# A change to a kernel

A Trainium2 kernel in raw Bass. Each change is traced through the code before it is run; then its result is given, and at the end why.

## The inputs

From the reference program:

~~~python
kernel_name = 'mk_seq_preln_d2_jaxref_r8_9f075a'
~~~

The reference program's inputs, by name, type and shape:

~~~text
L0_attn_x: float32 [1, 1024, 512]
L0_attn_Wqkv: float32 [512, 384]
L0_attn_bqkv: float32 [384]
L0_attn_Wo: float32 [128, 512]
L0_attn_bo: float32 [512]
L0_ffn_w1: float32 [1792, 512]
L0_ffn_mean_w1: float32 [1792, 512]
L0_ffn_w2: float32 [512, 1792]
L0_ffn_mean_w2: float32 [512, 1792]
L0_ffn_w3: float32 [1792, 512]
L0_ffn_mean_w3: float32 [1792, 512]
L1_attn_q_a_w: float32 [512, 192]
L1_attn_q_a_norm_w: float32 [192]
L1_attn_q_b_w: float32 [192, 6144]
L1_attn_kv_a_w: float32 [512, 128]
L1_attn_kv_a_norm_w: float32 [64]
L1_attn_kv_b_w: float32 [64, 8192]
L1_attn_o_w: float32 [4096, 512]
L1_attn_idx_wq_w: float32 [512, 2048]
L1_attn_idx_wk_w: float32 [512, 128]
L1_attn_idx_weights_w: float32 [512, 16]
L1_ffn_lora_A: float32 [8, 16, 512]
L1_ffn_lora_B: float32 [8, 512, 16]
L1_ffn_W: float32 [512, 512]
L1_ffn_bias: float32 [512]
L1_ffn_lora_weights: float32 [8]
~~~

## The kernel

This version passes the check below. Parts that the changes do not touch are left out, as marked.

~~~python
from contextlib import ExitStack
import numpy as np
import concourse.bass as bass
from concourse import mybir
F32 = mybir.dt.float32
F32R = mybir.dt.float32r
BF16 = mybir.dt.bfloat16
I8 = mybir.dt.int8
ALU = mybir.AluOpType
ACT = mybir.ActivationFunctionType
AXX = mybir.AxisListType.X
P = 128
S = 1024
HID = 512
NT = S // P
NK = HID // P
D0 = 128
INTER = 1792
NI = INTER // P
# ... lines 20 to 22 left out
IDXH, IDXD, TOPK = 16, 128, 128
PAIRS = HEADS // 2
LATW = QR + KR + ROPE + IDXH
LORA_N, LORA_R, LORA_SCALE = 8, 16, 2.0
EPS = 1e-5
BIG = 1.0e30
FUTURE = -3.0e38
TAKEN = -3.3e38
WCHUNKS = 2 * NI + 16
ROW_FREE = 9
RING = []
for _c in range(WCHUNKS):
    _slot = _c % 3 if _c < ROW_FREE else (_c - ROW_FREE) % 4
    _users = [_n for _n in range(_c) if RING[_n][0] == _slot]
    RING.append((_slot, _users[-1] if _users else None, len(_users)))
DOWN_CHUNKS = {0: 2, 1: 3, 2: 3, 3: 3, 4: 3, 5: 2}
W2_FROM = NI // 2
TRI = [P * (t * (t + 1) // 2) for t in range(NT + 1)]
INDEX_TILES = ((1, 2, 3), (4, 5), (6, 7))
INDEX_COLS = ((P, 512), (512, 768), (768, 1024))
STEPS = 3 * IDXH
PAIR_AT = {24: 0, 28: 1, 32: 2, 34: 3, 37: 4, 39: 5, 42: 6, 44: 7}
LATER = len(PAIR_AT)
TAIL_ORDER = [(_step[0], int(_step[1:])) for _step in
              "P8 P9 A0 P10 L0 P11 A1 P12 L1 P13 A2 P14 L2 P15 A3 L3".split()]
ROTATE_AFTER = {10: 0, 12: 1, 14: 2, 15: 3}
ROTATE_ROUND = {3: 0, 5: 1, 7: 2, 9: 3}
# ... lines 50 to 57 stand in the diff
    T20 T21 S2+ C0+ S3+ T22 T23 Q2+ C1+ T0+ Q3+ S4+ V3 T1+ S5+ S6+ C2+ S7+ T2+ T3+ C3+ Y0 T4+ Y1 T5+ Y2 S8+ T6+
    T7+ S9+ Y3"""
ACT_ORDER = """T10 T11 V0 T12 R0+ S11 S12 S13 T13 V1 T14 T15 S14 T16 T17 S15 T18 V2 T19 R1+ T20 T21 S0+ S1+ T22 W0 T23 S2+
    S3+ T0+ V3 T1+ R2+ W1 S4+ S5+ T2+ S6+ T3+ S7+ T4+ R3+ T5+ T6+ S8+ T7+ S9+ T8+ S10+ T9+"""
POOL_ORDER = """S8 S9 G0+ S10 S11 S12 R0+ G1+ S13 S14 S15 R1+ S0+ S1+ W0 S2+ G2+ S3+ W1 G3+ S4+ S5+ R2+ S6+ R3+ S7+"""
def steps(order, period):
    for step in order.split():
        ahead = step.endswith("+")
        pair = period + ahead
        if 0 <= pair < PAIRS and (pair or step[0] not in "QGR"):
            yield step[0], int(step[1:-1] if ahead else step[1:]), pair
Q_BANKS = (7, 7, 7, 3)
FINAL_BANKS = (7, 4, 5, 6)
Y_BANKS = (7, 6, 3, 6)
LAST_BANKS = (0, 2, 4, 5)
DOWN_FIRST = (7, 4, 5, 6, 0, 2, 1, 3)
NORM_ORDER = "T0 T1 T2 L0 T3 L1 L2 T4 T5 L3 T6 L4 T7 L5 L6 L7"
NORM_EVICT = "T0 T1 T2 L0 T3 L1 R T4 L2 T5 L3 T6 L4 T7 L5 L6 L7"
GROUPS = []
for _i in range(16):
    GROUPS.append([])
    for _c in range(1 if _i % NT < 4 else 2):
        GROUPS[_i].append((_c, sum(map(len, GROUPS))))
NG = sum(map(len, GROUPS))
GROUP = [(_i, _c, min(4, _i % NT + 1 - 4 * _c)) for _i in range(16) for _c, _g in GROUPS[_i]]
def build(nc, x_in, wqkv, bqkv, wo, bo, w1, m1, w2, m2, w3, m3, qa, qan, qb, kva, kvan, kvb, ow,
          iwq, iwk, iww, lA, lB, lW, lbias, lcoef, cos_q, sin_q, cos_k, sin_k, out,
          wq_d, wuvo_d, wfin_d):
    ctx = ExitStack()
    with ctx:
        def sem(name):
            return ctx.enter_context(nc.semaphore(name))
        def sbin(scope, name, shape, dt=F32):
            return scope.enter_context(nc.sbuf_tensor(name, shape, dt))
        def sb(name, shape, dt=F32):
            return sbin(ctx, name, shape, dt)
        x = sb("x", [P, NT * HID])
        xn_h = sb("xn_h", [P, NK, S], F32R)
        xn_l = sb("xn_l", [P, NK, S], F32R)
        ident = sb("ident", [P, P])
        ones = sb("ones", [P, P])
        stats = sb("stats", [P, NT * 6])
        mv = sb("mv", [P, NT, 2])
        rs_var = sb("rs_var", [P, 16])
        rs_sqrt = sb("rs_sqrt", [P, 16])
        rs_out = sb("rs_out", [P, 16])
        rs_tmp = sb("rs_tmp", [P, 16])
        table = sb("table", [P, 4])
        row_bc = sb("row_bc", [P, HID])
        n_scope = ExitStack()
        xn_t = sbin(n_scope, "xn_t", [P, 2, HID])
        n_scope.close()
        oT = sb("oT", [P, 2, HID], F32R)
        ps = ctx.enter_context(nc.psum_tensor("ps", [P, 8, 512], F32))
        pTx_h = xn_h[:].rearrange("p k s -> p (k s)").rearrange("p (b q) -> p b q", q=512)
        pTx_l = xn_l[:].rearrange("p k s -> p (k s)").rearrange("p (b q) -> p b q", q=512)
        w_scope = ExitStack()
        base = [sbin(w_scope, f"base{m}", [P, NI * 512]) for m in range(3)]
        sgn = [sbin(w_scope, f"sgn{m}", [P, NI * 512], I8) for m in range(3)]
        absum = sbin(w_scope, "absum", [P, WCHUNKS])
        coef = sbin(w_scope, "coef", [P, 3])
        a_scope = ExitStack()
        qkT_h = sbin(a_scope, "qkT_h", [P, 2, S], F32R)
        qkT_l = sbin(a_scope, "qkT_l", [P, 2, S], F32R)
        v_h = sbin(a_scope, "v_h", [P, NT, D0], F32R)
        v_l = sbin(a_scope, "v_l", [P, NT, D0], F32R)
        bq_col = sbin(a_scope, "bq_col", [P, 2])
        bv_bc = sbin(a_scope, "bv_bc", [P, D0])
        wo_h = sbin(a_scope, "wo_h", [P, HID], F32R)
        wo_l = sbin(a_scope, "wo_l", [P, HID], F32R)
        sm0 = sbin(a_scope, "sm0", [P, 4 * NT])
        wring = sbin(a_scope, "wring", [P, 3, 512])
        q_scope = ExitStack()
        wqkv_h = sbin(q_scope, "wqkv_h", [P, NK, 3 * D0], F32R)
        wqkv_l = sbin(q_scope, "wqkv_l", [P, NK, 3 * D0], F32R)
        q_scope.close()
        p0 = sbin(a_scope, "p0", [P, 3, S])
        a_scope.close()
        f_scope = ExitStack()
        weff = sbin(f_scope, "weff", [P, 3, 512])
        wc = sbin(f_scope, "wc", [P, 2, 2, 2, 512], F32R)
        wc_h, wc_l = wc[:, :, 0], wc[:, :, 1]
        w2_h = sbin(f_scope, "w2_h", [P, 2, 512], F32R)
        w2_l = sbin(f_scope, "w2_l", [P, 2, 512], F32R)
        hT_h = sbin(f_scope, "hT_h", [P, 2, S], F32R)
        hT_l = sbin(f_scope, "hT_l", [P, 2, S], F32R)
        f_scope.close()
        xn1 = p0[:, 0:2, :].rearrange("p a s -> p (a s)").rearrange("p (t n) -> p t n", t=4)
        weff2 = (weff[:, 2, :], p0[:, 2, 0:512])
        w_scope.close()
        l_scope = ExitStack()
        latT_h = sbin(l_scope, "latT_h", [P, 3, S], F32R)
        latT_l = sbin(l_scope, "latT_l", [P, 2, S], F32R)
        v3 = sbin(l_scope, "v3", [P, NT, 3 * KR], F32R)
        mbias = sbin(l_scope, "mbias", [P, TRI[NT]], BF16)
        cosq = sbin(l_scope, "cosq", [P, S])
        sinq = sbin(l_scope, "sinq", [P, S])
        i_scope = ExitStack()
        iw = sbin(i_scope, "iw", [P, NT, IDXH])
        ikT_h = sbin(i_scope, "ikT_h", [P, S], F32R)
        ikT_l = sbin(i_scope, "ikT_l", [P, S], F32R)
        iq_f = sbin(i_scope, "iq_f", [P, 2, 384])
        iqT_h = sbin(i_scope, "iqT_h", [P, 2, 384], F32R)
        iqT_l = sbin(i_scope, "iqT_l", [P, 2, 384], F32R)
        iwq_raw = sbin(i_scope, "iwq_raw", [P, 3, NK, IDXD])
        iwq_h = sbin(i_scope, "iwq_h", [P, 2, NK, IDXD], F32R)
# ... lines 164 to 166 left out
        t_scope = ExitStack()
# ... lines 168 to 177 left out
        t_scope.close()
        r_scope = ExitStack()
        qb_raw = sbin(r_scope, "qb_raw", [P, 2, 2, 2 * QKD])
        kvb_raw = sbin(r_scope, "kvb_raw", [KR, 2, 512])
        ow_raw = (sbin(r_scope, "ow_raw", [P, 2, HID])[:], xn_t[:])
        qbT = sbin(r_scope, "qbT", [P, 2, QR])
        kvbT = sbin(r_scope, "kvbT", [P, 4, KR])
        pr_out = sbin(r_scope, "pr_out", [P, 2, 512 + HID])
        pr_hl = sbin(r_scope, "pr_hl", [P, 2, 512 + HID], F32R)
        lA_sb = sbin(r_scope, "lA_sb", [P, HID])
        lB_sb = sbin(r_scope, "lB_sb", [P, NK, P])
        lBT = sbin(r_scope, "lBT", [P, HID])
        lc_col = sbin(r_scope, "lc_col", [P, 1])
        lc2_col = sbin(r_scope, "lc2_col", [P, 1])
        lW_sb = sbin(r_scope, "lW_sb", [P, NK, HID])
        wf = sbin(r_scope, "wf", [P, HID])
        wf_h = sbin(r_scope, "wf_h", [P, NK, HID], F32R)
# ... lines 195 to 197 left out
        r_scope.close()
        i_scope.close()
        h_scope = ExitStack()
# ... lines 201 to 205 left out
        wuvo_h = sbin(h_scope, "wuvo_h", [P, 2, HID], F32R)
        wuvo_l = sbin(h_scope, "wuvo_l", [P, 2, HID], F32R)
# ... lines 208 to 218 left out
        h_scope.close()
        l_scope.close()
        def sems(prefix, names):
            return [sem(prefix + n) for n in names.split()]
        ld_x, ld_a, ld_l, ld_e = sems("ld_", "x a l e")
# ... lines 224 to 228 left out
        at_w, at_proj, at_q, at_qkv, at_v = sems("at_", "w proj q qkv v")
        at_s, at_max, at_exp, at_tr, at_hi, at_lo = sems("at_", "s max exp tr hi lo")
# ... lines 231 to 236 left out
        lt_ld, lt_w, lt_mm, lt_ev, lt_norm, lt_tr, lt_hi, lt_lo = sems("lt_", "ld w mm ev norm tr hi lo")
# ... lines 238 to 252 left out
        def reach(e, signal, count):
            if count > 0:
                e.wait_ge(signal, count)
# ... lines 256 to 260 left out
        def mm3(pe, dst, lh, ll, rh, rl, start, stop):
            pe.matmul(dst, lh, rl, start=start, stop=False)
            pe.matmul(dst, ll, rh, start=False, stop=False)
            return pe.matmul(dst, lh, rh, start=False, stop=stop)
        def tile(t):
            return slice(t * P, (t + 1) * P)
        def xt(t):
            return x[:, t * HID:(t + 1) * HID]
# ... lines 269 to 288 left out
        def wt_chunk(chunk):
            m = min(chunk // NI, 2)
            return m, chunk - NI * m, 512 if m < 2 else 448
# ... lines 292 to 294 left out
        def w2_chunk(g):
            return base[2][:].rearrange("p (c n) -> p c n", c=NK)[:, :, tile(g)]
        def norm_buf(l, t):
            return xn1[:, t % 4, :] if l == 1 else xn_t[:, t % 2, :]
        def norm_bank(l, t):
            return ps[:, t % 2 if l != 1 else t if t < 4 else 6 + t % 2, :]
        def h_chunk(g, half):
            return base[half][:, g * 512:(g + 1) * 512]
        def row(v, n, parts=P):
            return v.rearrange("(a n) -> a n", a=1).broadcast_to([parts, n])
        @block.sync
        def _(sp):
            for t in range(NT):
                sp.dma_start(xt(t), x_in[0, tile(t), :]).then_inc(ld_x, 16)
            sp.dma_start(base[2][:, 0:NK * 3 * D0].rearrange("p (k n) -> p k n", k=NK),
                         wqkv.rearrange("(k p) n -> p k n", p=P)).then_inc(ld_a, 16)
            sp.dma_start(base[2][:, 2048:2048 + HID], wo).then_inc(ld_a, 16)
            with nc.allow_non_contiguous_dma(reason="a small bias column"):
                sp.dma_start(bq_col[:], bqkv[0:2 * D0].rearrange("(a p) -> p a", p=P)).then_inc(ld_a, 16)
            sp.dma_start(bv_bc[:], row(bqkv[2 * D0:3 * D0], D0)).then_inc(ld_a, 16)
            sp.dma_start(row_bc[:], row(bo, HID)).then_inc(ld_a, 16)
            pairs = ((w1, m1), (w3, m3), (w2, m2))
            for chunk in range(WCHUNKS):
                m, s, width = wt_chunk(chunk)
                rows, mrows = (a.rearrange("(c p) n -> p c n", p=P) for a in pairs[m])
                dst = base[m][:, s * width:(s + 1) * width]
                slot = ring(chunk)
                if m < 2:
                    ws, ms = rows[:, s, :], mrows[:, s, :]
                else:
# ... lines 325 to 331 stand in the diff
                elif number == 3:
                    sp.wait_ge(row_free, 1)
                sp.dma_start(dst, ms).then_inc(ld_w[number], 16)
                sp.dma_start(slot, ws).then_inc(ld_w[number], 16)
            sp.wait_ge(ff_up, 2 * NI)
            for a, w, src in ((0, QR, qa), (QR, KR + ROPE, kva), (QR + KR + ROPE, IDXH, iww)):
                sp.dma_start(wlat_raw[:, :, a:a + w], src.rearrange("(k p) n -> p k n", p=P)).then_inc(lt_ld, 16)
            sp.wait_ge(ff_y, NT)
            sp.dma_start(iwq_raw[:, 2], iwk.rearrange("(k p) n -> p k n", p=P)).then_inc(ik_ld, 16)
            def load_index(step):
                if step == 2:
                    sp.wait_ge(ik_w, 1)
                elif step > 2:
                    sp.wait_ge(ix_w, step - 2)
                sp.dma_start(iwq_raw[:, step % 3],
                             iwq.rearrange("(k p) n -> p k n", p=P)[:, :, ds(step % IDXH * IDXD, IDXD)])\
                    .then_inc(ix_slot[step % 3], 16)
            load_index(0)
            load_index(1)
            sp.dma_start(norm_bc[:, 0:QR], row(qan, QR)).then_inc(ld_l, 16)
            sp.dma_start(norm_bc[:, QR:QR + KR], row(kvan, KR)).then_inc(ld_l, 16)
            sp.dma_start(cosk[:], cos_k).then_inc(ld_l, 16)
            sp.dma_start(sink[:], sin_k).then_inc(ld_l, 16)
            sp.dma_start(cosq[:], cos_q).then_inc(ld_l, 16)
            sp.dma_start(sinq[:], sin_q).then_inc(ld_l, 16)
            def load_pair(j):
# ... lines 358 to 436 left out
            sp.dma_start(row_bc[:], row(lbias, HID)).then_inc(ld_e, 16)
# ... lines 438 to 443 left out
        def _(pool):
# ... lines 445 to 447 left out
            pool.affine_select(out=ident[:], in_=ident[:], compare_op=ALU.not_equal, fill=1.0, base=0,
                               pattern=[[-1, P]], channel_multiplier=1)
            pool.drain().then_inc(consts, 1)
            for chunk in range(WCHUNKS):
# ... lines 452 to 454 left out
                pool.tensor_tensor(slot, slot, base[m][:, s * width:(s + 1) * width], ALU.subtract).then_inc(wt_d, 1)
# ... lines 456 to 465 left out
            pool.affine_select(out=mbias[:, 0:P], in_=mbias[:, 0:P], compare_op=ALU.is_ge, fill=BIG, base=0,
# ... lines 467 to 471 left out
            def drop_later(phase):
                pool.wait_ge(ix_acc, (48, 80, 112)[phase])
                for t in INDEX_TILES[phase]:
                    d = acc[:, TRI[t] - P + t * P:TRI[t] + t * P]
                    pool.affine_select(out=d, in_=d, compare_op=ALU.is_ge, fill=FUTURE, base=0,
# ... lines 477 to 482 left out
            def lat_rotate(o):
# ... lines 484 to 488 left out
                pool.tensor_tensor(kt[:, :, o, 0, :], rope_t[:, 0], rope_t[:, 1], ALU.add if o else ALU.subtract)\
# ... lines 490 to 538 left out
            def rotate_add(p, i):
                pool.wait_ge(hd_rc, 4 * p + i + 1)
                pool.tensor_tensor(rop[:, i % 2, 0, :], rop[:, i % 2, 0, :], rop[:, i % 2, 1, :], ALU.add)\
# ... lines 542 to 548 left out
            for kind, i in TAIL_ORDER:
                if kind == "P":
                    split_pair(i)
                elif kind == "A":
# ... lines 553 to 559 left out
            def head_period(period):
                for kind, i, p in steps(POOL_ORDER, period):
                    if kind == "S":
                        w = (i % NT + 1) * P
                        pool.wait_ge(hd_rec, 8 * p + i // 2 + 1)
                        pool.tensor_scalar(pm[:, i % 4, 0:w], pm[:, i % 4, 0:w], smx[:, 32 + i:33 + i], 0.0,
                                           ALU.mult, ALU.add).then_inc(hd_p, 1)
                    elif kind == "G":
                        rotate_add(p, i)
                    elif kind == "R":
# ... lines 570 to 578 left out
            pool.wait_ge(ld_e, 48)
            for t in range(NT):
                pool.wait_ge(ln_xn, NT * 3 + t + 1)
                pool.tensor_tensor(xt(t), xt(t), row_bc[:], ALU.add).then_inc(en_bias, 1)
        @block.scalar
        def _(act):
            COPY = ACT.Copy
            def sqrt(k, n, first=0):
                c = slice(first, first + n)
                act.wait_ge(rs_v, k + 1)
                act.activation(rs_sqrt[:, c], rs_var[:, c], ACT.Sqrt).then_inc(rs_s, 1)
            def norm_hi(l, t):
                act.wait_ge(ln_tr, NT * l + t + 1)
                act.activation(xn_h[:, :, tile(t)], norm_bank(l, t).rearrange("p (k s) -> p k s", k=NK),
                               COPY).then_inc(ln_hi, 1)
            chunks = list(range(WCHUNKS))
            def weight_chunk():
                chunk = chunks.pop(0)
                m, s, width = wt_chunk(chunk)
                slot = ring(chunk)
                act.wait_ge(wt_d, chunk + 1)
                act.activation(sgn[m][:, s * width:(s + 1) * width], slot, ACT.Sign)
                act.drain()
                act.activation(slot, slot, ACT.Abs, accum_out=absum[:, chunk:chunk + 1])
                act.drain().then_inc(wt_abs, 1)
            sqrt(0, NT)
            for t in range(NT):
# ... lines 606 to 619 stand in the diff
                act.activation(wc_h[:, g % 2, k, :], ps[:, 4 + k, :], COPY).then_inc(ff_hi, 1)
            def weight_down(g):
# ... lines 622 to 642 stand in the diff
                        sqrt(1, 4)
                        weight_hi(0, 0)
# ... lines 645 to 652 stand in the diff
            act.activation(table[:, 1:2], ones[:, 0:1], ACT.Silu)
            for t in range(4, NT):
                norm_hi(1, t)
            def gate_silu(g, half):
                act.wait_ge(ff_gate, 2 * g + half + 1)
                reach(act, ff_mul, 2 * (g - 1) + half + 1)
                act.activation(xn_t[:, half, :], ps[:, half, :], ACT.Silu).then_inc(ff_silu, 1)
            def down_hi(g):
                reach(act, fd_mm, g - 1)
                act.wait_ge(ff_w2, g + 1)
                act.activation(w2_h[:, g % 2, :].rearrange("p (c n) -> p c n", c=NK), w2_chunk(g), COPY)\
                    .then_inc(fd_whi, 1)
                for half in range(2):
                    act.wait_ge(ff_mul, 2 * g + half + 1)
                    act.activation(hT_h[:, g % 2, 512 * half:512 * half + 512], h_chunk(g, half), COPY)\
                        .then_inc(fd_hhi, 1)
            for g in range(NI):
                if g + 1 < NI:
                    weight_hi(g + 1, 0)
                gate_silu(g, 0)
                gate_silu(g, 1)
                if g + 1 < NI:
                    weight_hi(g + 1, 1)
                for _ in range(DOWN_CHUNKS.get(g, 0)):
                    weight_chunk()
                if g >= W2_FROM:
                    weight_down(2 * (g - W2_FROM))
                    weight_down(2 * (g - W2_FROM) + 1)
            down_hi(0)
            for g in range(1, NI):
# ... lines 683 to 691 left out
            for step in NORM_EVICT.split():
                t = int(step[1:] or 0)
                if step[0] == "T":
                    act.wait_ge(ln_tr, NT * 2 + t + 1)
                    act.activation(xn_h[:, :, tile(t)], ps[:, t % 2, :].rearrange("p (k s) -> p k s", k=NK),
# ... lines 697 to 792 left out
            def head_period(period):
                for kind, i, p in steps(ACT_ORDER, period):
                    if kind == "S":
# ... lines 796 to 799 left out
                    elif kind == "T":
# ... lines 801 to 806 left out
                    elif kind == "V":
# ... lines 808 to 812 left out
                    elif kind == "W":
# ... lines 814 to 825 left out
        def _(dve):
# ... lines 827 to 829 left out
            def newton(k, n, first=0):
# ... lines 831 to 839 left out
                dve.tensor_scalar(q, q, -0.5, 1.5, ALU.mult, ALU.add)
# ... lines 841 to 843 left out
            def split(hi, lo, src):
                dve.tensor_copy(hi, src)
                dve.drain()
                return dve.tensor_tensor(lo, src, f(hi), ALU.subtract)
            def norm_stats(l, k):
                for t in range(NT if l == 0 else 0):
                    dve.wait_ge(ld_x, 16 * NT)
                    dve.bn_stats(stats[:, 6 * t:6 * t + 6], xt(t))
                dve.drain()
                for t in range(NT):
                    dve.bn_aggr(mv[:, t, :], stats[:, 6 * t:6 * t + 6])
                dve.drain()
                dve.tensor_scalar(rs_var[:, 0:NT], mv[:, :, 1], EPS, None, ALU.add)
                rsqrt(k, NT)
            def norm_lo(l, t):
                dve.wait_ge(ln_hi, NT * l + t + 1)
                dve.tensor_tensor(xn_l[:, :, tile(t)], norm_bank(l, t).rearrange("p (k s) -> p k s", k=NK),
                                  f(xn_h[:, :, tile(t)]), ALU.subtract).then_inc(ln_lo, 1)
            def norm_scale(l, t):
                if t >= (4 if l == 1 else 2):
                    dve.wait_ge(ln_tr, NT * l + t - (3 if l == 1 else 1))
                dve.tensor_scalar(norm_buf(l, t), xt(t), mv[:, t, 0:1], rs_out[:, t:t + 1],
                                  ALU.subtract, ALU.mult).then_inc(ln_xn, 1)
            def half_norm(k, first):
                dve.drain()
                for t in range(first, first + 4):
                    dve.bn_aggr(mv[:, t, :], stats[:, 6 * t:6 * t + 6])
# ... lines 871 to 889 stand in the diff
            dve.drain().then_inc(row_free, 1)
            for u in range(4):
                m, n = divmod(u, 2)
                c = slice(512 * n, 512 * n + 512)
# ... lines 894 to 904 stand in the diff
            def means(m, a, b):
                dve.tensor_reduce(coef[:, m:m + 1], ps[:, 7, a:b], AXX, ALU.add)
                dve.drain()
                dve.tensor_scalar(coef[:, m:m + 1], coef[:, m:m + 1], 1.0 / (INTER * HID), None, ALU.mult)
                dve.drain()
            def effective(s, k):
                dve.scalar_tensor_tensor(weff[:, k, :], sgn[k][:, ds(s * 512, 512)], coef[:, k:k + 1],
                                         base[k][:, ds(s * 512, 512)], ALU.mult, ALU.add).then_inc(ff_we, 1)
            def effective_down(s):
                reach(dve, ff_tr2, s - 1)
                sg, bs, dst = (a.rearrange("p (c n) -> p c n", c=NK) for a in (sgn[2][:], base[2][:], weff2[s % 2]))
                dve.scalar_tensor_tensor(dst, sg[:, :, ds(s * P, P)], coef[:, 2:3], bs[:, :, ds(s * P, P)],
                                         ALU.mult, ALU.add).then_inc(ff_we2, 1)
            def weight_lo(g, k):
                dve.wait_ge(ff_hi, 2 * g + k + 1)
                dve.tensor_tensor(wc_l[:, g % 2, k, :], ps[:, 4 + k, :], f(wc_h[:, g % 2, k, :]),
                                  ALU.subtract).then_inc(ff_lo, 1)
# ... lines 922 to 928 stand in the diff
                    effective(0, 0)
                    means(1, NI, 2 * NI)
                    effective(0, 1)
                    half_norm(1, 0)
                    for t in range(4):
                        norm_scale(1, t)
                    weight_lo(0, 0)
                    weight_lo(0, 1)
                if kind == "S":
                    dve.wait_ge(at_s, i + 1)
                    dve.tensor_reduce(sm0[:, i:i + 1], two_banks(2 * (i % 2)), AXX, ALU.max)
                    dve.drain()
                    dve.tensor_scalar(sm0[:, NT + i:NT + i + 1], sm0[:, i:i + 1], -float(D0) ** -0.5, None, ALU.mult)\
                        .then_inc(at_max, 1)
                elif kind == "T":
                    for c in range(2):
                        dve.wait_ge(at_hi, 2 * i + c + 1)
                        dst = (slice(None), slice(4 * c, 4 * c + 4), tile(i % 4))
                        dve.tensor_tensor(pTx_l[dst], ps[:, 4 + c, :].rearrange("p (k s) -> p k s", k=4),
                                          f(pTx_h[dst]), ALU.subtract).then_inc(at_lo, 1)
                elif kind == "O":
                    dve.wait_ge(at_ohi, i + 1)
                    dve.tensor_tensor(oT[:, 1, :], ps[:, 6, :], f(oT[:, 0, :]), ALU.subtract).then_inc(at_ot, 1)
                    dve.reciprocal(sm0[:, 3 * NT + 4 * i:3 * NT + 4 * i + 4], sm0[:, 2 * NT + 4 * i:2 * NT + 4 * i + 4])
                    dve.drain()
                    if i == 1:
                        for t in range(4):
                            norm_lo(1, t)
                else:
                    dve.wait_ge(at_y, i + 1)
                    dve.scalar_tensor_tensor(xt(i), ps[:, 7 - i % 2, :], sm0[:, 3 * NT + i:3 * NT + i + 1], xt(i),
                                             ALU.mult, ALU.add).then_inc(at_x, 1)
# ... lines 961 to 965 left out
            for t in range(4, NT):
                norm_scale(1, t)
                if t >= 5:
                    norm_lo(1, t - 1)
            effective(1, 0)
            norm_lo(1, NT - 1)
# ... lines 972 to 986 left out
            for g in range(NI):
                for k in range(2 if g + 1 < NI else 0):
                    weight_lo(g + 1, k)
                    if g + 2 < NI:
                        effective(g + 2, k)
                gate_mul(g, 0)
                if g == NI - 1:
                    down_lo(0)
                gate_mul(g, 1)
                if g == W2_FROM - 1:
                    dve.wait_ge(wt_tot, 2)
                    means(2, 2 * NI, WCHUNKS)
                if W2_FROM - 1 <= g < NI - 1:
                    effective_down(2 * (g - W2_FROM + 1))
                    effective_down(2 * (g - W2_FROM + 1) + 1)
            for g in range(1, NI):
                down_lo(g)
            def down_add(i):
                dve.wait_ge(ff_y, i + 1)
                dve.tensor_tensor(xt(i), xt(i), ps[:, i, :], ALU.add).then_inc(ff_x, 1)
# ... lines 1007 to 1015 left out
            norm_scale(2, 0)
            norm_scale(2, 1)
            down_add(4)
            down_add(5)
            norm_lo(2, 0)
            norm_scale(2, 2)
            down_stats(4)
            down_add(6)
            norm_lo(2, 1)
            norm_scale(2, 3)
# ... lines 1026 to 1028 left out
            norm_lo(2, 2)
            down_stats(7)
            half_norm(4, 4)
            for t in range(4, NT):
                norm_scale(2, t)
                norm_lo(2, t - 1)
            norm_lo(2, NT - 1)
# ... lines 1036 to 1048 left out
            def lat_means(c, w):
                dve.tensor_reduce(rs_var[:, NT * c:NT * c + NT], lat_sq[:, :, 0:w], AXX, ALU.add)
                dve.drain()
                dve.tensor_scalar(rs_var[:, NT * c:NT * c + NT], rs_var[:, NT * c:NT * c + NT], 1.0 / w, EPS,
                                  ALU.mult, ALU.add)
# ... lines 1054 to 1087 left out
            def index_sum(step):
                head, tiles = step % IDXH, index_tiles(step)
                for n, t in tiles:
# ... lines 1091 to 1094 left out
                    else:
                        dve.wait_ge(ix_acc, n - len(tiles) + 1)
                        dve.scalar_tensor_tensor(acc_of(t), score(n, t), w, acc_of(t), ALU.mult, ALU.add)\
# ... lines 1098 to 1132 left out
            def output_add(i, bank, last):
                dve.tensor_tensor(xt(i), xt(i), ps[:, bank, :], ALU.add).then_inc(hd_x, 1)
# ... lines 1135 to 1137 left out
            def head_period(period):
                for kind, i, p in steps(DVE_ORDER, period):
                    if kind == "S":
# ... lines 1141 to 1144 left out
                        dve.tensor_tensor_reduce(out=pm[:, i % 4, 0:w], in0=two_banks(2 * (i % 2), w),
                                                 in1=mbias[:, TRI[t]:TRI[t + 1]], scale=1.0, scalar=3.0 * BIG,
                                                 op0=ALU.add, op1=ALU.min, accum_out=smx[:, i:i + 1])\
                            .then_inc(hd_max, 1)
                    elif kind == "C":
                        dve.wait_ge(hd_exp, 16 * p + 2 * i + 2)
                        dve.reciprocal(smx[:, 32 + 2 * i:34 + 2 * i], smx[:, 16 + 2 * i:18 + 2 * i]).then_inc(hd_rec, 1)
                    elif kind == "T":
# ... lines 1153 to 1158 left out
                    elif kind == "V":
# ... lines 1160 to 1162 left out
                        dve.tensor_tensor(ol_f[r, b, :], ps[r, 6, :], ol_f[r, b, :], ALU.add).then_inc(hd_of, 1)
                    elif kind == "Q":
# ... lines 1165 to 1175 left out
            norm_stats(3, 6)
            for t in range(NT + 2):
                if t < NT:
                    norm_scale(3, t)
                if 1 <= t <= NT:
                    norm_lo(3, t - 1)
                if t >= 2:
                    dve.wait_ge(en_bias, t - 1)
                    dve.wait_ge(en_y, t - 1)
                    dve.tensor_tensor(xt(t - 2), xt(t - 2), ps[:, 2 + (t + 1) % 2, :], ALU.add).then_inc(en_o, 1)
        @block.tensor
        def _(pe):
            pe.wait_ge(consts, 1)
            def norm_tile(l, t):
                pe.wait_ge(ln_xn, NT * l + t + 1)
                if t >= (6 if l == 1 else 2):
                    pe.wait_ge(ln_lo, NT * l + t - 1)
                for k in range(NK):
                    last = pe.transpose(norm_bank(l, t)[:, tile(k)], norm_buf(l, t)[:, tile(k)], ident[:])
                last.then_inc(ln_tr, 1)
            for t in range(NT):
                norm_tile(0, t)
            pe.wait_ge(ln_lo, NT)
            pe.wait_ge(at_w, 1)
            for u in range(4):
                m, n = divmod(u, 2)
                c = slice(512 * n, 512 * n + 512)
                for k in range(NK):
# ... lines 1204 to 1216 stand in the diff
                    pe.wait_ge(ff_lo, 2 * (g - 1) + k + 1)
                for c in range(NK):
                    last = pe.transpose(ps[:, 4 + k, tile(c)], weff[:, k, tile(c)], ident[:])
                last.then_inc(ff_tr, 1)
            def transposes_down(g):
                pe.wait_ge(ff_we2, g + 1)
                reach(pe, ff_w2, g - 1)
# ... lines 1224 to 1236 stand in the diff
                        last = mm3(pe, ps[:, 2 * (i % 2) + n, :], qkT_h[:, 0, tile(i)], qkT_l[:, 0, tile(i)],
                                   qkT_h[:, 1, c], qkT_l[:, 1, c], True, True)
                    last.then_inc(at_s, 1)
# ... lines 1240 to 1254 stand in the diff
                    for k in range(NT):
                        if i == 1 and k == 5:
                            transposes(0, 0)
                            transposes(0, 1)
                        last = mm3(pe, ps[:, 6, :], v_h[:, k, :], v_l[:, k, :], pTx_h[:, k, :], pTx_l[:, k, :],
                                   k == 0, k == NT - 1)
                    last.then_inc(at_o, 1)
                    if i == 1:
                        for t in range(4):
# ... lines 1264 to 1269 stand in the diff
                        True, True).then_inc(at_y, 1)
            def project(g, k, half, done):
                tokens = slice(512 * half, 512 * half + 512)
                pe.wait_ge(ff_lo, 2 * g + k + 1)
                if g == 0:
                    pe.wait_ge(ln_lo, NT + 4 * half + 4)
                if k == 0:
                    reach(pe, ff_silu, 2 * (g - 1) + half + 1)
                else:
                    reach(pe, ff_mul, 2 * (g - 1) + half + 1)
                for c in range(NK):
                    last = mm3(pe, ps[:, 2 * k + half, :], wc_h[:, g % 2, k, tile(c)], wc_l[:, g % 2, k, tile(c)],
                               xn_h[:, c, tokens], xn_l[:, c, tokens], c == 0, c == NK - 1)
                last.then_inc(done, 1)
            project(0, 0, 0, ff_gate)
            project(0, 1, 0, ff_up)
            for t in range(4, NT):
                norm_tile(1, t)
            transposes(1, 0)
            project(0, 0, 1, ff_gate)
            transposes(1, 1)
            project(0, 1, 1, ff_up)
            for g in range(1, NI):
                for k, done in ((0, ff_gate), (1, ff_up)):
                    if g + 1 < NI:
                        transposes(g + 1, k)
                    if k == 1 and g >= W2_FROM:
# ... lines 1297 to 1300 left out
                if g == W2_FROM - 1:
                    pe.wait_ge(wt_abs, WCHUNKS)
                    pe.matmul(ps[:, 7, 2 * NI:WCHUNKS], ones[:], absum[:, 2 * NI:WCHUNKS], start=True, stop=True)\
                        .then_inc(wt_tot, 1)
            def down(g, i):
                pe.wait_ge(fd_w, g + 1)
                pe.wait_ge(fd_h, 2 * g + i // 4 + 1)
                return mm3(pe, ps[:, i, :], hT_h[:, g % 2, tile(i)], hT_l[:, g % 2, tile(i)],
                           w2_h[:, g % 2, :], w2_l[:, g % 2, :], g == 0, g == NI - 1)
            for g in range(NI - 2):
                for i in DOWN_FIRST if g == 0 else range(NT):
                    if g == 0:
                        if i == 7:
                            pe.wait_ge(ff_w2, NI)
                        elif i < 4:
                            pe.wait_ge(ff_mul, 2 * (NI - 1) + i % 2 + 1)
                    last = down(g, i)
                last.then_inc(fd_mm, 1)
            for i in range(NT):
                down(NI - 2, i)
                down(NI - 1, i).then_inc(ff_y, 1)
            for step in NORM_ORDER.split():
# ... lines 1323 to 1325 left out
                else:
# ... lines 1327 to 1331 left out
                    for k in range(NK):
                        last = mm3(pe, ps[:, 2 + t % 4, 0:LATW], xn_h[:, k, tile(t)], xn_l[:, k, tile(t)],
# ... lines 1334 to 1336 left out
            for b in range(2):
                c = slice(512 * b, 512 * b + 512)
                for k in range(NK):
                    last = mm3(pe, ps[:, b, :], iwq_h[:, 1, k, :], iwq_l[:, 1, k, :], xn_h[:, k, c], xn_l[:, k, c],
                               k == 0, k == NK - 1)
                last.then_inc(ik_mm, 1)
            def index_project(step):
# ... lines 1344 to 1349 left out
                for k in range(NK):
                    last = mm3(pe, ps[:, par, 0:c.stop - c.start], iwq_h[:, par, k, :], iwq_l[:, par, k, :],
                               xn_h[:, k, c], xn_l[:, k, c], k == 0, k == NK - 1)
# ... lines 1353 to 1362 left out
            def index_scores(step):
                par, first = step % 2, INDEX_COLS[step // IDXH][0]
                pe.wait_ge(ix_qlo, step + 1)
                for n, t in index_tiles(step):
# ... lines 1367 to 1371 left out
                    for b in range(1 if t < 4 else 2):
                        c = slice(512 * b, min(w, 512 * b + 512))
                        last = mm3(pe, ps[:, score_bank(n) + b, 0:c.stop - c.start], iqT_h[:, par, q], iqT_l[:, par, q],
# ... lines 1375 to 1416 left out
            def queries(p, i):
# ... lines 1418 to 1431 left out
                mm3(pe, ps[:, bank, :], wq_h[:, slot, 0, w], wq_l[:, slot, 0, w],
# ... lines 1433 to 1459 left out
            def output(i, p, bank, first, last):
                for q in ((p - 1, p) if not first and not last else (p,)):
                    one = mm3(pe, ps[:, bank, :], ol_h[:, q % 2, tile(i)], ol_l[:, q % 2, tile(i)],
                              wuvo_h[:, q % 2, :], wuvo_l[:, q % 2, :], q == p - 1 or first or last, q == p)
                one.then_inc(hd_y, 1)
            def head_period(period):
                for kind, i, p in steps(PE_ORDER, period):
                    if kind == "S":
# ... lines 1468 to 1476 left out
                        for b in range(1 if t < 4 else 2):
                            c = slice(512 * b, min(w, 512 * b + 512))
                            done = mm3(pe, ps[:, 2 * (i % 2) + b, 0:c.stop - c.start], qc_h[p % 2][:, h, tile(t)],
                                       qc_l[p % 2][:, h, tile(t)], latT_h[:, 2, c], latT_l[:, 1, c], True, True)
                        done.then_inc(hd_s, 1)
                    elif kind == "T":
# ... lines 1483 to 1489 left out
                    elif kind == "V":
# ... lines 1491 to 1509 left out
                    elif kind == "Q":
                        queries(p, i)
                    elif kind == "Y":
# ... lines 1513 to 1533 left out
            for t in range(NT + 1):
                if t < NT:
                    norm_tile(3, t)
                if t:
# ... lines 1538 to 1542 left out
                    for k in range(NK):
                        last = mm3(pe, ps[:, 2 + t % 2, :], xn_h[:, k, tile(t - 1)], xn_l[:, k, tile(t - 1)],
# ... lines 1545 to 1561 left out
def kernel(**inputs):
# ... lines 1563 to 1566 left out
    for name, a in [(n, inputs[n]) for n in _INS] + list(rope_tables().items()):
        a = np.ascontiguousarray(a)
        arrays[f"in_{name}"] = a
        args.append(nc.dram_tensor(f"in_{name}", a.shape, F32, kind="ExternalInput").ap())
    args.append(nc.dram_tensor("out", (1, S, HID), F32, kind="ExternalOutput").ap())
    for name, shape in (("wq", (2, QR, PAIRS * 256)), ("wuvo", (2, PAIRS * P, HID)),
                        ("wfin", (2, P, NK * HID))):
        args.append(nc.dram_tensor(name, shape, F32).ap())
    build(nc, *args)
    return _run(nc, [arrays], core_ids=[0]).results[0]["out"]
~~~

## The check

Each version is built for the chip and then run in the instruction-level simulator with its race detector on. The run must end, and the outputs must be finite and agree with the reference within bounds. A version can fail by a data race, a semaphore race, a deadlock, NaN or inf, wrong values, a read of memory that it has not written, or a refusal by the build. The simulator fills memory that was never written with NaN and refuses most reads of bytes that still belong to an earlier tile. The race detector takes semaphore waits and drains, with what follows from them, as order. Queue order serves between TensorE's matmuls and transposes, except in the row-tile case below; on another engine it does not order a compute instruction's write after an earlier compute instruction's read, whatever the distance. It also counts as data races, when nothing orders them, two engines on one PSUM bank and 32-partition quadrant, reads included; two matmuls from different row tiles of one tiling mode into one bank and quadrant; and two Pool instructions in which different Q7 cores both read or both write the same 16 partitions, the cores being counted from each operand's start partition. A wait on an engine's compute instruction covers its earlier compute instructions. Most reads of SBUF or PSUM bytes last written under another tensor's name are refused, padding included.

## Change 1, to the kernel above

~~~diff
--- before.py
+++ after.py
@@ -50,8 +50,12 @@
 LAT_AT = 9
 def ds(start, size):
     return bass.ds(start, size)
-ATT_ORDER = [(_step[0], int(_step[1:])) for _step in
-             "S0 S1 S2 T0 S3 T1 S4 T2 S5 T3 S6 O0 T4 Y0 Y1 S7 Y2 T5 Y3 T6 T7 O1 Y4 Y5 Y6 Y7".split()]
+def items(order):
+    return [(step[0], int(step[1:])) for step in order.split()]
+ATT_PE = items("S0 S1 V0 V1 S2 T0 V2 V3 S3 T1 V4 V5 S4 T2 V6 V7 S5 T3 S6 O0 T4 S7 Y0 Y1 T5 Y2 Y3 T6 T7 O1 "
+               "Y4 Y5 Y6 Y7")
+ATT_ACT = items("S0 C2 S1 C2 S2 T0 C2 S3 T1 C2 S4 T2 C1 S5 T3 C1 S6 C2 O0 T4 C1 S7 T5 C1 T6 T7 O1")
+ATT_DVE = items("S0 S1 S2 T0 S3 V0 T1 S4 T2 S5 V1 T3 S6 W0 O0 T4 S7 Y0 Y1 T5 Y2 Y3 T6 T7 O1 Y4 Y5 Y6 Y7")
 PE_ORDER = """T9 Q0+ S11 T10 V0 S12 T11 Q1+ T12 S13 T13 V1 T14 S14 T15 S15 T16 T17 V2 S0+ T18 T19 S1+ Q2+ T20 T21 S2+ S3+
     T22 T23 Q3+ S4+ T0+ V3 T1+ T2+ S5+ S6+ T3+ S7+ Y0 Y1 T4+ T5+ Y2 S8+ S9+ T6+ T7+ Y3 S10+ T8+"""
 DVE_ORDER = """C4 S10 T8 Q0+ T9 T10 S11 T11 V0 S12 T12 C5 S13 Q1+ C6 T13 V1 T14 S14 T15 S15 T16 T17 C7 S0+ T18 T19 S1+ V2
@@ -325,7 +329,7 @@
                     c = slice((s % 4) * 448, (s % 4) * 448 + 448)
                     ws, ms = rows[:, s // 4, c], mrows[:, s // 4, c]
                 if chunk == 2 * NI:
-                    sp.wait_ge(at_w, 1)
+                    sp.wait_ge(at_w, 2)
                 number, last, _ = RING[chunk]
                 if last is not None:
                     sp.wait_ge(wt_abs, last + 1)
@@ -606,14 +610,14 @@
                 norm_hi(0, t)
                 if t >= 1:
                     weight_chunk()
+            for _ in range(3):
+                weight_chunk()
             for u in range(4):
                 act.wait_ge(at_proj, u + 1)
                 if u >= 2:
                     act.wait_ge(at_qkv, u - 1)
                 act.activation(xn_t[:, u % 2, :], ps[:, u, :], ACT.Identity,
                                bias=bq_col[:, u // 2:u // 2 + 1]).then_inc(at_q, 1)
-                weight_chunk()
-            for _ in range(6):
                 weight_chunk()
             def weight_hi(g, k):
                 act.wait_ge(ff_tr, 2 * g + k + 1)
@@ -622,21 +626,21 @@
                 act.wait_ge(ff_tr2, g + 1)
                 act.activation(w2_chunk(g), ps[:, 6 + g % 2, :].rearrange("p (c n) -> p c n", c=NK), COPY)\
                     .then_inc(ff_w2, 1)
-            for kind, i in ATT_ORDER:
+            for kind, i in ATT_ACT:
                 if kind == "S":
                     act.wait_ge(at_max, i + 1)
                     act.activation(p0[:, i % 3, :], two_banks(2 * (i % 2)), ACT.Exp,
                                    bias=sm0[:, NT + i:NT + i + 1], scale=float(D0) ** -0.5,
                                    accum_out=sm0[:, 2 * NT + i:2 * NT + i + 1])
                     act.drain().then_inc(at_exp, 1)
-                    weight_chunk()
+                elif kind == "C":
+                    for _ in range(i):
+                        weight_chunk()
                 elif kind == "T":
                     for c in range(2):
                         act.wait_ge(at_tr, 2 * i + c + 1)
                         act.activation(pTx_h[:, 4 * c:4 * c + 4, tile(i % 4)],
                                        ps[:, 4 + c, :].rearrange("p (k s) -> p k s", k=4), COPY).then_inc(at_hi, 1)
-                    if i in (4, 5):
-                        weight_chunk()
                 elif kind == "O":
                     if i == 1:
                         act.activation(table[:, 0:1], ones[:, 0:1], ACT.Sqrt)
@@ -645,8 +649,6 @@
                         weight_hi(0, 1)
                     act.wait_ge(at_o, i + 1)
                     act.activation(oT[:, 0, :], ps[:, 6, :], COPY).then_inc(at_ohi, 1)
-                    if i == 0:
-                        weight_chunk()
             for t in range(4):
                 norm_hi(1, t)
             sqrt(2, 4, 4)
@@ -871,19 +873,17 @@
                 dve.drain()
                 dve.tensor_scalar(rs_var[:, first:first + 4], mv[:, first:first + 4, 1], EPS, None, ALU.add)
                 rsqrt(k, 4, first)
-            def norm(l, k):
-                norm_stats(l, k)
-                for t in range(NT):
-                    norm_scale(l, t)
-                    if t >= 1:
-                        norm_lo(l, t - 1)
-                norm_lo(l, NT - 1)
-                dve.drain()
-            norm(0, 0)
-            dve.wait_ge(ld_a, 80)
             raw = base[2][:, 0:NK * 3 * D0].rearrange("p (k n) -> p k n", k=NK)
-            split(wqkv_h[:], wqkv_l[:], raw)
-            split(wo_h[:], wo_l[:], base[2][:, 2048:2048 + HID])
+            norm_stats(0, 0)
+            for t in range(NT):
+                norm_scale(0, t)
+                if t >= 1:
+                    norm_lo(0, t - 1)
+                if t == 1:
+                    dve.wait_ge(ld_a, 80)
+                if 1 <= t <= NK:
+                    split(wqkv_h[:, t - 1, :], wqkv_l[:, t - 1, :], raw[:, t - 1, :])
+            norm_lo(0, NT - 1)
             dve.drain().then_inc(at_w, 1)
             for t in range(NT):
                 dve.tensor_tensor(xt(t), xt(t), row_bc[:], ALU.add)
@@ -894,11 +894,11 @@
                 dve.wait_ge(at_q, u + 1)
                 split(qkT_h[:, m, c], qkT_l[:, m, c], xn_t[:, u % 2, :])
                 dve.drain().then_inc(at_qkv, 1)
-            for b in range(2):
+            def values(b):
                 dve.wait_ge(at_proj, 5 + b)
                 tmp = xn_t[:, b, :].rearrange("p (k s) -> p k s", k=4)
                 for i in range(4):
-                    dve.tensor_tensor(tmp[:, i, :], ps[:, 4 + b, tile(i)], bv_bc[:], ALU.add)
+                    dve.tensor_tensor(tmp[:, i, :], ps[:, 6 + b, tile(i)], bv_bc[:], ALU.add)
                 dve.drain()
                 split(v_h[:, 4 * b:4 * b + 4, :], v_l[:, 4 * b:4 * b + 4, :], tmp)
                 dve.drain().then_inc(at_v, 1)
@@ -922,7 +922,14 @@
             def row_stats(i):
                 dve.wait_ge(at_x, i + 1)
                 dve.bn_stats(stats[:, 6 * i:6 * i + 6], xt(i))
-            for kind, i in ATT_ORDER:
+            for kind, i in ATT_DVE:
+                if kind == "V":
+                    values(i)
+                    continue
+                if kind == "W":
+                    split(wo_h[:], wo_l[:], base[2][:, 2048:2048 + HID])
+                    dve.drain().then_inc(at_w, 1)
+                    continue
                 if kind == "O" and i == 1:
                     dve.wait_ge(wt_tot, 1)
                     means(0, 0, NI)
@@ -1204,13 +1211,12 @@
                     last = mm3(pe, ps[:, u, :], wqkv_h[:, k, tile(m)], wqkv_l[:, k, tile(m)],
                                xn_h[:, k, c], xn_l[:, k, c], k == 0, k == NK - 1)
                 last.then_inc(at_proj, 1)
-            for t in range(NT):
+            def value_tile(t):
                 for k in range(NK):
-                    last = mm3(pe, ps[:, 4 + t // 4, tile(t % 4)], xn_h[:, k, tile(t)], xn_l[:, k, tile(t)],
+                    last = mm3(pe, ps[:, 6 + t // 4, tile(t % 4)], xn_h[:, k, tile(t)], xn_l[:, k, tile(t)],
                                wqkv_h[:, k, tile(2)], wqkv_l[:, k, tile(2)], k == 0, k == NK - 1)
                 if t % 4 == 3:
                     last.then_inc(at_proj, 1)
-            pe.wait_ge(at_qkv, 4)
             def transposes(g, k):
                 pe.wait_ge(ff_we, 2 * g + k + 1)
                 if g:
@@ -1224,13 +1230,18 @@
                 for c in range(NK):
                     last = pe.transpose(ps[:, 6 + g % 2, tile(c)], weff2[g % 2][:, tile(c)], ident[:])
                 last.then_inc(ff_tr2, 1)
-            for kind, i in ATT_ORDER:
+            for kind, i in ATT_PE:
+                if kind == "V":
+                    value_tile(i)
+                    continue
                 if kind == "T" and i == 7:
                     pe.wait_ge(wt_abs, 2 * NI)
                     pe.wait_ge(at_x, 3)
                     pe.matmul(ps[:, 7, 0:2 * NI], ones[:], absum[:, 0:2 * NI], start=True, stop=True).then_inc(wt_tot, 1)
                 if kind == "S":
-                    if i >= 2:
+                    if i == 0:
+                        pe.wait_ge(at_qkv, 4)
+                    elif i >= 2:
                         pe.wait_ge(at_exp, i - 1)
                     for n in range(2):
                         c = slice(512 * n, 512 * n + 512)
@@ -1240,15 +1251,13 @@
                 elif kind == "T":
                     pe.wait_ge(at_exp, i + 1)
                     for c in range(2):
-                        if i == 0:
-                            pe.wait_ge(at_v, c + 1)
-                        else:
-                            pe.wait_ge(at_lo, 2 * i + c - 1)
+                        reach(pe, at_lo, 2 * i + c - 1 if i else 0)
                         for k in range(4):
                             last = pe.transpose(ps[:, 4 + c, tile(k)], p0[:, i % 3, tile(4 * c + k)], ident[:])
                         last.then_inc(at_tr, 1)
                 elif kind == "O":
                     pe.wait_ge(at_lo, 8 * (i + 1))
+                    pe.wait_ge(at_v, 2)
                     if i:
                         pe.wait_ge(at_ot, i)
                         pe.wait_ge(at_x, 4)
@@ -1264,6 +1273,8 @@
                             norm_tile(1, t)
                 else:
                     pe.wait_ge(at_ot, i // 4 + 1)
+                    if i == 0:
+                        pe.wait_ge(at_w, 2)
                     if i >= 2:
                         pe.wait_ge(at_x, i - 1)
                     mm3(pe, ps[:, 7 - i % 2, :], oT[:, 0, tile(i % 4)], oT[:, 1, tile(i % 4)], wo_h[:], wo_l[:],
~~~

### Trace

1. The diff, in order:
 - The single ATT_ORDER becomes ATT_PE, ATT_ACT and ATT_DVE, with new kinds V (values), C (weight chunks) and W (wo split).
 - SP: chunk 28 waits `at_w` 2 instead of 1.
 - ACT: weight chunks move (ring slots, `absum`, `wt_abs`); the calls inside S, T and O become C items.
 - DVE: `norm` is inlined; the `wqkv` split goes per k between the norms; the `wo` split moves to W0 with a second `at_w`.
 - DVE: `values(b)` reads PSUM banks 6+b instead of 4+b and runs at V.
 - PE: `value_tile(t)` writes banks 6+t//4 and runs inside the attention order; `at_qkv` 4 moves into S0; T loses its `at_v` wait; O waits `at_v` 2; Y0 waits `at_w` 2.

2. Chunk counts. NI = 14, so 2*NI = 28. Before: 7 + 4 + 6 + 8 (S) + 2 (T4, T5) + 1 (O0) = 28. After: 7 + 3 + 4 = 14, then C items 2+2+2+2+1+1+2+1+1 = 14, total 28. DOWN_CHUNKS adds 16, giving WCHUNKS = 44. The counts agree.

3. Can the ring deadlock? RING gives chunks 9, 10, 11, 12 the slots 0, 1, 2, 3; chunk 12 is the first that waits `row_free`. ACT now takes chunks 7, 8, 9 before `at_proj` 1, and 10 to 13 in the u loop. `row_free` comes from DVE after `at_w` 1 and the row_bc adds, before its first `at_q` wait, so it needs nothing of ACT beyond norm_hi(0, 7). ACT runs norm_hi(0, 7) before chunk 6. No cycle here.

4. Is `at_w` sound? PE's projections wait `at_w` 1, incremented by the DVE drain after the four k splits (t = 1..4, `1 <= t <= NK`) and norm_lo(0, 7). W0 gives 2. SP's chunk 28 is the first to write base[2], at columns 0:448, and waits 2, so both raw regions have been read. PE Y0 waits 2; DVE reaches W0 after S6, without needing Y0. Closed.

5. PSUM banks 6 and 7. V0 to V3 write bank 6, V4 to V7 bank 7. O0 writes bank 6 only after `pe.wait_ge(at_v, 2)`, and Y0 in bank 7 is later. Banks 4 and 5 are then free for T0, which is why its `at_v` wait could go. `at_proj` reaches 5 after V3 and 6 after V7, matching `5 + b`. Closed.

6. The temporary of `values` is `xn_t[:, b, :]`. `n_scope.close()` stands right before `oT`, which has the same size, so the two share bytes. ACT writes `oT[:, 0, :]` at O0 after `at_o` 1, which PE gives after `at_v` 2, so the temporary is finished by then. Closed.

7. The V tiles read `wqkv_h[:, k, tile(2)]` and `wqkv_l` later than before. Who owns those bytes then? `wqkv_h` and `wqkv_l` are [P, 4, 384] in 4-byte elements, 6144 bytes each per partition, 12288 together. `q_scope.close()` is followed directly by `p0 = sbin(a_scope, "p0", [P, 3, S])`, 3*1024*4 = 12288 bytes. The scope is closed while `a_scope` stays open, so p0 takes exactly the bytes of the two tensors.
 ACT's S0 writes `p0[:, 0, :]`, bytes 0 to 4095 of that region. The value columns of wqkv_h lie at 1536*k + 1024 .. 1536*k + 1535: k = 0 at 1024..1535 and k = 1 at 2560..3071 are inside; k = 2 begins at 4096, in `p0[:, 1]`.

8. Is anything ordering V0 against Exp 0? PE order is S0 S1 V0 V1 S2. Exp 0 waits `at_max` 1, which DVE gives after `at_s` 1. `at_s` 1 is the increment on the last matmul of S0, so it covers PE work up to S0 only. V0 and V1 come after it and wait on nothing new. ACT may therefore write p0[:, 0] while V0 and V1 read the same bytes as wqkv_h. In the earlier code all value matmuls preceded S0 on PE, so `at_s` covered them. No semaphore joins the pair now: an SBUF read-write race between PE and ACT.

9. Later trips of the same fault. PE S2 waits `at_exp` 1, so V2 and V3 run after Exp 0 has surely written p0[:, 0], and read k = 0 and k = 1 of wqkv_h as exponentials under another tensor's name. S3 waits `at_exp` 2, so V4 finds p0[:, 1] overwritten as well: bytes 4096..8191, holding k = 2 and 3 of wqkv_h and k = 0 of wqkv_l. This is a certain read of foreign bytes, but V0 and V1 stand earlier.

10. xn_h is a second shared store: `pTx_h` is a view of xn_h with b*512 + q flat. ACT's T0 writes all eight blocks at `tile(0)`, which as [k, s] is token tiles 0 and 4 of every k. V4 reads token tile 4 of xn_h after PE T1, which waited `at_lo` 1 and 2. So V4 certainly reads transposed probabilities in place of normalised x. T1 overwrites tiles 1 and 5, and V5 follows T1 on PE with ACT's T1 copies unordered against it. That is wrong values and a further race, both later than step 8.

11. Removed lines elsewhere. The drain that ended `norm` is gone, but `dve.drain().then_inc(at_w, 1)` follows norm_lo(0, 7). `split` still drains between its copy and its subtract. S0 carries `at_qkv` 4, so banks 0 to 3 have been consumed before the scores overwrite them. Nothing new there.

12. Weighing. The wait and chunk counts close; the buffer lifetimes do not. The earliest fault is V0/V1 on PE reading wqkv_h beside Exp 0 on ACT writing p0 over it, with no order between them. The detector's rule takes waits and drains as order, so the pair counts on any timing. Right behind it come the certain foreign read at V2 and the destroyed xn_h tile at V4, so a refused read is the main alternative should the checker meet that before the race. The forecast is a data race.

Verdict before the run: it fails with a data race (chance of passing: 3 in 100).

### Result

The version failed with a data race.

~~~text
RaceCondition: Single-core race (core 0)
WRITE(p0) without proper synchronization with prior op READ(wqkv_h) which is PE instruction #106, but this WRITE is only synchronized with PE instructions through #86.
Prior Instruction I-9200 :  PE Matmult out=[dt.float32@ps_set+3200:[[4096, 128], [1, 128]]] in=[dt.float32r@wqkv_h_set+256:[[1536, 128], [1, 128]], dt.float32r@xn_l_set+128:[[4096, 128], [1, 128]]] start_tensor_calc=False stop_tensor_calc=False tile_size=(128, 128) tile_position=(0, 0) 
Current Instruction I-2013 : ACT Activation wait:S[at_max]>=1 out=[dt.float32@p0_set:[[3072, 128], [1, 1024]], dt.float32@sm0_set+16:[[32, 128], [1, 1]]] in=[dt.float32@ps_set:[[4096, 128], [1, 1024]], dt.float32@sm0_set+8:[[32, 128], [1, 1]], 0.08838834764831845, 0] func=ActivationFunctionType.Exp 
~~~

## Trying a fix

Steps 8 to 10. PE #106 is V1's second matmul, k = 0: `ps` offset 3200 is bank 6, column 128. #86 ends S0; 6 (S1), 12 (V0) and 2 make 106. `p0` must wait for every V; T0 must follow them.

~~~diff
--- before.py
+++ after.py
@@ -53,5 +53,5 @@
 def items(order):
     return [(step[0], int(step[1:])) for step in order.split()]
-ATT_PE = items("S0 S1 V0 V1 S2 T0 V2 V3 S3 T1 V4 V5 S4 T2 V6 V7 S5 T3 S6 O0 T4 S7 Y0 Y1 T5 Y2 Y3 T6 T7 O1 "
+ATT_PE = items("S0 S1 V0 V1 V2 V3 V4 V5 V6 V7 S2 T0 S3 T1 S4 T2 S5 T3 S6 O0 T4 S7 Y0 Y1 T5 Y2 Y3 T6 T7 O1 "
                "Y4 Y5 Y6 Y7")
 ATT_ACT = items("S0 C2 S1 C2 S2 T0 C2 S3 T1 C2 S4 T2 C1 S5 T3 C1 S6 C2 O0 T4 C1 S7 T5 C1 T6 T7 O1")
@@ -630,4 +630,6 @@
                 if kind == "S":
                     act.wait_ge(at_max, i + 1)
+                    if i == 0:
+                        act.wait_ge(at_proj, 6)
                     act.activation(p0[:, i % 3, :], two_banks(2 * (i % 2)), ACT.Exp,
                                    bias=sm0[:, NT + i:NT + i + 1], scale=float(D0) ** -0.5,
~~~

`at_proj` reaches 6 at V7, so Exp 0 follows every read of `wqkv_h` and `wqkv_l`. T0 now follows V7 on PE, so `at_tr` also protects `xn_h` and `xn_l`. No V waits on ACT's Exp, so no cycle arises; S2 waits for Exp 0 only after V7. Banks 6 and 7 keep their `at_v` guard, and no space is added. The remaining risk is a hidden fault in the moved splits or chunks. Chance of passing: 90 in 100.

The patched version passed the check.

The pass confirms that the wait and the new order close the race; the patched version was not run on a chip. It was one run of both edits, so neither is proven alone. The patch cures the fault. It gives up the spreading of V2 to V7 between later scores and the overlap of V0 and V1 with Exp 0, which was the race itself. The value columns could instead be copied to `wo_h` and `wo_l`, unwritten until W0. That was not run, and it would protect the weights alone: because of `xn_h`, V4 would still have to precede T0, V5 T1 and V6 T2.

## Why change 1 failed

The deciding rule is the check's: between engines only semaphore waits and drains, with what follows from them, count as order. Before the change all value matmuls preceded S0 on PE, so `at_s` 1, and through it `at_max` 1, covered their reads before Exp 0 wrote `p0`.

A chip would be harmed too: S2 waits `at_exp` 1, so V2 would read exponentials as weights.

The trace in hindsight. Step 8 decided it, on the byte layout of step 7. The result settles the doubt of step 12 about which objection comes first: the race, before any refused foreign read.

Steps 9 and 10 were not reached, since the check stopped earlier, but the printed code supports both. The patched version has neither fault. `act.wait_ge(at_proj, 6)` holds Exp 0 until V7 is done, and `V7 S2 T0` puts every value read of `xn_h` and `xn_l` before PE's T0, which the `pTx_h` and `pTx_l` writes must await.

To carry over. When instructions move later in an engine's order, list every buffer they read whose bytes are reused, whether by a closed scope or a view. Then check that waits or drains, directly or by way of other engines, put each overwrite after the moved reads.
